# A change to a kernel

A Trainium2 kernel in raw Bass. Each change is traced through the code before it is run; then its result is given, and at the end why.

## The inputs

From the reference program:

~~~python
kernel_name = 'mk_decoder_postln_d1_seqx_r8_bb0b5a'
~~~

The reference program's inputs, by name, type and shape:

~~~text
x: float32 [16, 128, 128]
ctx_1024: float32 [16, 128, 128]
L0_attn_Wq: float32 [128, 128]
L0_attn_bq: float32 [128]
L0_attn_Wk: float32 [128, 128]
L0_attn_bk: float32 [128]
L0_attn_Wv: float32 [128, 128]
L0_attn_bv: float32 [128]
L0_attn_Wo: float32 [128, 128]
L0_attn_bo: float32 [128]
L0_attn_Weq: float32 [128, 128]
L0_attn_beq: float32 [128]
L0_attn_Wek: float32 [128, 128]
L0_attn_bek: float32 [128]
L0_attn_amp_w: float32 [16, 128]
L0_attn_amp_b: float32 [16]
L0_attn_ph_w: float32 [16, 128]
L0_attn_ph_b: float32 [16]
L0_attn_mix_w: float32 [16, 8, 8]
L0_attn_mix_b: float32 [16, 8]
L0_attn_ln_g: float32 [128]
L0_attn_ln_b: float32 [128]
L0_xattn_Wq: float32 [128, 128]
L0_xattn_bq: float32 [128]
L0_xattn_Wk: float32 [128, 128]
L0_xattn_bk: float32 [128]
L0_xattn_Wv: float32 [128, 128]
L0_xattn_bv: float32 [128]
L0_xattn_Wo: float32 [128, 128]
L0_xattn_bo: float32 [128]
L0_ffn_gate_w: float32 [16, 128]
L0_ffn_w1: float32 [16, 128, 64]
L0_ffn_w3: float32 [16, 128, 64]
L0_ffn_w2: float32 [16, 64, 128]
~~~

## The kernel

This version passes the check below. Parts that the changes do not touch are left out, as marked.

~~~python
import math
from contextlib import ExitStack
import concourse.bass as bass
from concourse import mybir
F32 = mybir.dt.float32
BF16 = mybir.dt.bfloat16
U8 = mybir.dt.uint8
ACT = mybir.ActivationFunctionType
ALU = mybir.AluOpType
AX = mybir.AxisListType
NB = 16
S = 128
D = 128
H = 16
HD = D // H
NE = 16
INTER = 64
# ... lines 18 to 24 left out
NG = H // GH
Q_PART = (0, 0, 0, 1, 1, 2)
# ... lines 27 to 29 left out
KC = NE * INTER // 128
TC = 512
NCH = NB * S // TC
# ... lines 33 to 51 left out
def slot_batch(n):
    return Batch2(n // 4, n % 4)
# ... lines 54 to 56 left out
def build(nc, a, k, out):
    with ExitStack() as ctx:
        def sb(name, shape, dt=F32):
            return ctx.enter_context(nc.sbuf_tensor(name, shape, dt))
        def sem(name):
            return ctx.enter_context(nc.semaphore(name))
        ident = sb("ident", [128, 128])
        neg_ident = sb("neg_ident", [128, 128], BF16)
# ... lines 65 to 72 stand in the diff
        bias_perm = sb("bias_perm", [7, D])
        mix_n = sb("mix_n", [128, HD])
        mix_bd_n = sb("mix_bd_n", [128, H, HD])
        mix_bd = sb("mix_bd", [128, D])
        bv_cols = sb("bv_cols", [128, 128])
# ... lines 78 to 81 left out
        gate_t = sb("gate_t", [128, NE])
# ... lines 83 to 93 left out
        x_t = sb("x_t", [128, NB * S])
        c_t = sb("c_t", [128, NB * S])
# ... lines 96 to 105 left out
        w1 = sb("w1", [128, NE * INTER])
        w3 = sb("w3", [128, NE * INTER])
        w2 = sb("w2", [128, KC, D])
        pf = sb("pf", [128, 2, 2, S])
        rest = sb("rest", [128, 2, 2, S])
        parts = [sb(f"parts{p}", [128, 2, 3, 2, S], BF16) for p in range(2)]
        stk = [sb(f"stk{p}", [128, 2, H, 2, S], BF16) for p in range(2)]
        stk2 = [stk[k % 2][:].rearrange("p a h u t -> p a (h u t)")[:, :, k // 2 * H * S:k // 2 * H * S + H * S]
                .rearrange("p a (h t) -> p a h t", t=S) for k in range(4)]
        scr1 = nc.dram_tensor("parts1_dram", (NB, 2, 3, 128, 2, S), BF16, kind="Internal").ap()
        scr2 = nc.dram_tensor("parts2_dram", (NB, 2, 3, 128, S), BF16, kind="Internal").ap()
# ... lines 117 to 120 left out
        decayed_e = sb("decayed_e", [128, 2, GH, S])
        shift = sb("shift", [128, 2, GH], BF16)
        top = sb("top", [128, 2, H], BF16)
        top_t = sb("top_t", [128, 2, S], BF16)
        prob = [sb(f"prob{p}", [128, GH, S]) for p in range(2)]
        prob_t = [sb(f"prob_t{p}", [128, GH, S]) for p in range(2)]
        prob2 = prob + prob_t
        pvs = sb("pvs", [128, NG, S])
# ... lines 129 to 137 left out
        zero_col = sb("zero_col", [128, 1])
        stats = sb("stats", [128, 2, 6])
        mv = sb("mv", [128, 2, 2])
        veps = sb("veps", [128, 2])
        rstd = sb("rstd", [128, 2])
# ... lines 143 to 154 stand in the diff
        fveps = sb("fveps", [128, 4])
        frstd = sb("frstd", [128, 4])
        fout = sb("fout", [128, 4, D])
        x1 = x_tok
        x2 = c_tok
        bank = [ctx.enter_context(nc.psum_tensor(f"bank{i}", [128, 512], F32)) for i in range(8)]
# ... lines 161 to 170 left out
        in_ffn = sem("in_ffn")
# ... lines 172 to 177 left out
        stored = sem("stored")
        class Layer:
            def __init__(self, n, kinds, spills):
# ... lines 181 to 197 left out
                self.shifted = sem(f"shifted{n}")
# ... lines 199 to 204 left out
                self.pv_ev = sem(f"pv_ev{n}")
# ... lines 206 to 214 left out
        L1, L2 = Layer(1, slice(0, 2), 1), Layer(2, slice(0, 1), 1)
# ... lines 216 to 224 left out
        turn1 = sem("turn1")
        turn1_ev = sem("turn1_ev")
        x1_out = sem("x1_out")
        v2_mm = sem("v2_mm")
        v2_ready = sem("v2_ready")
# ... lines 230 to 236 stand in the diff
        route_t = sem("route_t")
        route_ev = sem("route_ev")
        gate_mm = sem("gate_mm")
# ... lines 240 to 246 stand in the diff
        inner_g = sem("inner_g")
        frs = sem("frs")
        FT = 10
# ... lines 250 to 259 stand in the diff
            sp.dma_start(ident[:], k["ident"]).then_inc(in_const, 16)
            def load_x(c, done):
                sp.dma_start(x_tok[:, 4 * c:4 * c + 4, :],
                             a["x"][4 * c:4 * c + 4].rearrange("b t d -> t b d")).then_inc(done, 16)
            names = ["L0_attn_Wq", "L0_attn_Weq", "L0_attn_Wk", "L0_attn_Wek", "L0_attn_Wv",
                     "L0_attn_Wo", "L0_xattn_Wq", "L0_xattn_Wk", "L0_xattn_Wv", "L0_xattn_Wo"]
            for i, n in enumerate(names):
                sp.dma_start(wn[:, i, :], a[n]).then_inc(in_qk if i < 4 else in_w, 16)
                if i == 3:
                    load_x(0, in_x0)
            for c in range(1, 4):
                load_x(c, in_x)
            for c in range(4):
# ... lines 273 to 279 stand in the diff
                             a["L0_ffn_w3"].rearrange("e h i -> h e i")).then_inc(in_ffn, 16)
                sp.dma_start(w2[:], a["L0_ffn_w2"].rearrange("(c e) i h -> (e i) c h", e=2)).then_inc(in_ffn, 16)
            def spill(L, b):
                sp.wait_ge(L.low, b.n + 1)
                if L is L1:
                    sp.dma_start(scr1[bass.ds(b.n, 1)].rearrange("b a c p u t -> p (b a c) u t"),
                                 parts[b.par][:].rearrange("p a c u t -> p (a c) u t")).then_inc(L.spilled[b.par], 16)
                else:
                    sp.dma_start(scr2[bass.ds(b.n, 1)].rearrange("b a c p t -> p (b a c) t"),
                                 parts[b.par][:, :, :, 0, :].rearrange("p a c t -> p (a c) t")
                                 ).then_inc(L.spilled[b.par], 16)
            def stack(L, b):
                sp.wait_ge(L.spilled[b.par], b.pair * L.spill_step + L.spill_step)
                if L is L1:
                    if not isinstance(b.n, int) or b.n >= 2:
                        sp.wait_ge(L.scores, NG * b.n - NG)
                    stacked = L.stacked[b.par]
                else:
                    if not isinstance(b.n, int) or b.n >= 4:
                        sp.wait_ge(L.shifted, NG * b.n - 3 * NG)
                    else:
                        sp.wait_ge(L1.scores, NG * NB - (NG if b.n == 0 else 0))
                    stacked = L.stacked[b.buf]
                if L is L1:
                    src = scr1[bass.ds(b.n, 1)].rearrange("b a c (f h) u t -> a (b c) f (h u t)", h=H)
                    dst = stk[b.par][:].rearrange("p a h u t -> p a (h u t)")
                else:
                    src = scr2[bass.ds(b.n, 1)].rearrange("b a c (f h) t -> a (b c) f (h t)", h=H)
                    dst = stk2[b.buf].rearrange("p a h t -> p a (h t)")
                n = HD
                for at, reps in ((0, 3), (3, 2), (5, 1)):
                    part = Q_PART[at]
                    for r in range(reps):
                        sp.dma_start(dst[(at + r) * n:(at + r + 1) * n, 0, :], src[0, part]
                                     ).then_inc(stacked, 16)
                    sp.dma_start(dst[at * n:(at + reps) * n, 1, :],
                                 src[1, 0:reps].rearrange("c r x -> (c r) x")
                                 ).then_inc(stacked, 16)
            def pair1(p):
                for par in range(2):
# ... lines 320 to 322 left out
                    if isinstance(p, int) and p == 0:
                        sp.wait_ge(zeroed[par], 1)
# ... lines 325 to 328 left out
            with sp.Fori(1, NB // 2 - 1) as p:
# ... lines 330 to 335 left out
                        spill(L2, b.back(-1))
                    stack(L2, b)
            spill(L2, Batch2(0, 0))
            quad2(0)
# ... lines 340 to 348 stand in the diff
            def rows(dst, src):
                n = src.shape[0]
                pool.dma_start(dst, src.unsqueeze(0).broadcast_to([128, n])).then_inc(in_rows, 16)
            for r, n in enumerate(("L0_attn_bq", "L0_attn_beq", "L0_attn_bk", "L0_attn_bek", "L0_xattn_bq",
                                   "L0_xattn_bk", "L0_attn_bv")):
                pool.dma_start(bias_rows[r:r + 1, :], a[n].unsqueeze(0)).then_inc(in_bias, 16)
# ... lines 355 to 363 left out
            pool.memset(stk[1][:].rearrange("p a h u t -> p (a h u t)").bitcast(F32), 0.0).then_inc(zeroed[1], 1)
# ... lines 365 to 369 left out
            def remainder(L, b):
# ... lines 371 to 373 left out
                pool.tensor_tensor(rest[:, :, L.kinds, :], pf[:, :, L.kinds, :], parts[b.par][:, :, 0, L.kinds, :],
                                   ALU.subtract).then_inc(L.rest, 1)
            def lowest(L, b):
                pool.wait_ge(L.mid, b.n + 1)
                with nc.allow_low_precision(reason="the third of three parts"):
                    pool.tensor_tensor(parts[b.par][:, :, 2, L.kinds, :], rest[:, :, L.kinds, :],
                                       parts[b.par][:, :, 1, L.kinds, :], ALU.subtract).then_inc(L.low, 1)
            def mix_values(b):
# ... lines 382 to 385 left out
                row = vsz[:, bass.ds(b.n, 1), :].rearrange("p b n -> p (b n)")
                val = row[:, 0:D]
                sup = row[:, D:2 * D].rearrange("p (h f) -> p h f", f=HD)
                c1 = coef[:, 0, bass.ds(b.n, 1), :].rearrange("p b h -> p (b h)").unsqueeze(2)
                c2 = coef[:, 1, bass.ds(b.n, 1), :].rearrange("p b h -> p (b h)").unsqueeze(2)
                ma = mixa[:].rearrange("p (h f) -> p h f", f=HD)
                mb = mixb[:].rearrange("p (h f) -> p h f", f=HD)
                pool.tensor_tensor(ma, sup, c1.broadcast_to([128, H, HD]), ALU.mult).then_inc(L1.v_step, 1)
                pool.tensor_tensor(mb[:, :, 1:HD], sup[:, :, 0:HD - 1], c2.broadcast_to([128, H, HD - 1]),
                                   ALU.mult).then_inc(L1.v_step, 1)
                pool.tensor_tensor(mb[:, :, 0:1], sup[:, :, HD - 1:HD], c2, ALU.mult).then_inc(L1.v_step, 1)
# ... lines 397 to 401 left out
            def inverse_root(b, which):
# ... lines 403 to 416 left out
                pool.tensor_tensor(neg_bias[:, c], neg_mean[:, c], rstd[:, c], ALU.mult).then_inc(root[which], 1)
            def gain_and_sum(b):
                pool.wait_ge(centre, b.n + 1)
                pool.tensor_tensor(gained[:], centred[:], ln_g[:], ALU.mult).then_inc(gain, 1)
# ... lines 421 to 425 left out
            def power(L, b, which, step, per, steps):
                pool.wait_ge(L.tail, b.n * steps + step)
# ... lines 428 to 454 left out
            pool.tensor_tensor(xb_all[:], x_tok[:], bo1[:].unsqueeze(1).broadcast_to([128, NB, D]),
                               ALU.add).then_inc(pool_set, 1)
            pool.tensor_tensor(xl_all[:], x_tok[:], ln_b[:].unsqueeze(1).broadcast_to([128, NB, D]),
# ... lines 458 to 461 left out
            with pool.Fori(3, 6) as p:
                pair1(p)
            pair1(6)
            def residual_bias(lo, hi):
                pool.wait_ge(x1_out, hi)
                pool.tensor_tensor(xb_all[:, lo:hi, :], x1[:, lo:hi, :],
                                   bo2[:].unsqueeze(1).broadcast_to([128, hi - lo, D]), ALU.add).then_inc(xb2, 1)
            def values2(b):
# ... lines 470 to 474 left out
                pool.tensor_copy(vmix[b.par][:, :, 0, :],
                                 v2_all[:, bass.ds(b.n, 1), :].rearrange("p b (h f) -> p (b h) f", f=HD)
                                 ).then_inc(L2.v_ready, 1)
            def slot2(b):
                if b.back(5).live:
                    power(L2, b.back(5), 0, 4, 1, TAIL2)
                if b.back(-3).live:
                    remainder(L2, b.back(-3))
                if b.back(1).live:
                    values2(b.back(1))
                if b.back(-3).live:
                    lowest(L2, b.back(-3))
# ... lines 487 to 498 left out
            slot2(slot_batch(0))
            slot1(9, 0)
            slot2(slot_batch(1))
            residual_bias(8, 12)
            slot1(9, 1)
            slot2(slot_batch(2))
            slot1(10, 0)
            slot2(slot_batch(3))
            residual_bias(12, NB)
            slot2(slot_batch(4))
# ... lines 509 to 519 stand in the diff
                if not isinstance(b.n, int) or b.n >= 1:
                    pe.wait_ge(L.proj_ev, b.n * 2)
                    if decayed:
                        pe.wait_ge(L.ent_ev, b.n * 2)
                    elif not isinstance(b.n, int) or b.n >= 5:
                        pe.wait_ge(L.top_t_ev, b.n - 4)
                xt = x_t[:, bass.ds(b.n * S, S)]
                if decayed:
                    for side in range(2):
                        for ent in range(2):
                            m = pe.matmul(bank[6][:, 256 * side + 128 * ent:256 * side + 128 * ent + 128],
                                          wqk1[:, side, ent, :, :].rearrange("p f h -> p (f h)"),
                                          xt, start=True, stop=True)
                else:
                    pe.matmul(bank[6][:, 0:128], xw_t[:, 0, :], xt, start=True, stop=True)
                    m = pe.matmul(bank[6][:, 128:256], xw_t[:, 1, :], c_t[:, bass.ds(b.n * S, S)],
                                  start=True, stop=True)
                m.then_inc(L.proj_done, 1)
            def score(b, g):
# ... lines 539 to 543 left out
                for j in range(GH):
                    m = pe.matmul(bank[g % 2][:, 128 * j:128 * j + 128], stk[b.par][:, 0, GH * g + j, 0, :],
                                  stk[b.par][:, 1, GH * g + j, 0, :], start=(j == 0), stop=True,
# ... lines 547 to 549 left out
                for j in range(GH):
                    m = pe.matmul(bank[2][:, 128 * j:128 * j + 128], stk[b.par][:, 0, GH * g + j, 1, :],
                                  stk[b.par][:, 1, GH * g + j, 1, :], start=True, stop=True)
                m.then_inc(L1.scores, 1)
            def subtract_max(b, g):
                u = b.n * NG + g
                pe.wait_ge(L1.maxed, u + 1)
                pe.matmul(bank[g % 2][:].rearrange("p (h t) -> p h t", h=GH), neg_ident[:],
                          shift[:, g % 2, :].unsqueeze(2).broadcast_to([128, GH, S]),
                          start=False, stop=True, skip_group_check=True).then_inc(L1.shifted, 1)
            def turn(b, g):
# ... lines 561 to 564 left out
                for j in range(GH):
                    t = pe.transpose(bank[3][:, 128 * j:128 * j + 128], prob[g % 2][:, j, :], ident[:])
# ... lines 567 to 587 left out
            def score_t(b, g):
# ... lines 589 to 602 left out
                m.then_inc(L2.shifted, 1)
            def weigh(L, b, g):
# ... lines 605 to 611 left out
                if g == 0:
                    pe.wait_ge(L.v_ready, b.n + 1)
                    if not isinstance(b.n, int) or b.n >= 2:
                        pe.wait_ge(L.pv_ev, b.n - 1)
# ... lines 616 to 620 left out
            def to_tokens(L, b, steps, read):
                pe.wait_ge(L.pv_ev, b.n + 1)
# ... lines 623 to 629 left out
            def turn_out(L, b):
                pe.wait_ge(L.normed, b.n + 1)
                pe.transpose(bank[7][:, 0:128], attn_o[:], ident[:]).then_inc(L.o_t, 1)
# ... lines 633 to 680 left out
            def slot2(bb):
                for g in range(NG):
                    unit2(bb, g)
# ... lines 684 to 688 left out
            pe.wait_ge(dve_set, DV_BIAS)
            pe.transpose(bank[3][:, 128:135], bias_perm[:], ident[0:7, 0:7])
            pe.transpose(bank[3][:, 135:142], bias_rows[:], ident[0:7, 0:7]).then_inc(pe_set, 1)
# ... lines 692 to 697 left out
            pe.wait_ge(dve_set, DV_QK)
# ... lines 699 to 707 left out
            pe.transpose(bank[2][:, 256:304], gates_n[:], ident[0:48, 0:48]).then_inc(pe_set, 1)
            project(L1, Batch(0, 1), True)
            pe.wait_ge(dve_set, DV_MIX)
            pe.transpose(bank[3][:, 0:128], mix_bd_n[:].rearrange("p h f -> p (h f)"), ident[:]).then_inc(pe_set, 1)
# ... lines 712 to 714 left out
            pe.wait_ge(dve_set, DV_SUP)
# ... lines 716 to 718 left out
            pe.wait_ge(dve_set, DV_WALL)
            pe.wait_ge(act_set, 4)
            for b in range(NB):
                if b >= 4:
                    pe.wait_ge(dve_set, DV_WALL + b - 3)
# ... lines 724 to 728 left out
            for c in range(4):
                pe.wait_ge(act_set, c + 2)
                for j in range(4):
                    t = pe.transpose(bank[C_BANK[c]][:, 128 * j:128 * j + 128], c_tok[:, 4 * c + j, :], ident[:])
# ... lines 733 to 735 left out
            def turn_chunk(x, c, to, done):
                for j in range(4):
                    t = pe.transpose(bank[to][:, 128 * j:128 * j + 128], x[:, 4 * c + j, :], ident[:])
                t.then_inc(done, 1)
# ... lines 740 to 766 left out
                turn_chunk(x1, c, 1, turn1)
            def logits(lo, hi, to):
                for b in range(lo, hi):
                    m = pe.matmul(bank[to][:, NE * (b - lo):NE * (b - lo) + NE], x_t[:, 128 * b:128 * b + 128],
# ... lines 771 to 781 stand in the diff
                    pe.wait_ge(L2.tail, 4 * TAIL2)
                    turn_chunk(x2, 0, 1, turn2)
                if n == 13:
                    pe.wait_ge(turn2_ev, 1)
# ... lines 786 to 794 left out
            with pe.Fori(2, 6) as p:
# ... lines 796 to 801 left out
            for n in range(NB + 1, NB + 3):
                for g in range(NG):
# ... lines 804 to 808 left out
                    unit2(slot_batch(n - NB - 1), g)
# ... lines 810 to 815 left out
            slot2(slot_batch(2))
            slot2(slot_batch(3))
            turn_x1(3)
            with pe.Fori(1, 3) as q:
                for i4 in range(4):
                    slot2(Batch2(q, i4))
            for n in range(12, NB + 3):
# ... lines 823 to 832 stand in the diff
                xt = x_t[:, bass.ds(c * TC, TC)]
                if late:
                    pe.wait_ge(silu, u - 1)
                pe.matmul(bank[kk % 2][:], w1[:, 128 * kk:128 * kk + 128], xt, start=True, stop=True
# ... lines 837 to 850 stand in the diff
                    m = pe.matmul(bank[6][:, 128 * t:128 * t + 128], actt[kk % 2][:, 128 * t:128 * t + 128],
                                  w2[:, kk, :], start=(kk == 0 and t == 0), stop=(kk == KC - 1),
                                  skip_group_check=True)
                m.then_inc(down, 1)
            def chunk(c):
                for kk in range(KC):
                    up(c, kk)
                    if kk >= 1:
                        down_product(c, kk - 1)
                    elif not isinstance(c, int) or c >= 1:
                        down_product(c - 1, KC - 1)
                    if isinstance(c, int):
                        route_second(c, kk)
            def route_second(c, kk):
                if (c, kk) == (0, 0):
                    slot2(slot_batch(NB + 3))
                if (c, kk) == (0, 2):
                    pe.wait_ge(L2.tail, NB * TAIL2)
                    turn_chunk(x2, 2, 7, turn2)
                if (c, kk) == (0, 3):
                    pe.wait_ge(turn2_ev, 3)
                    turn_chunk(x2, 3, 7, turn2)
# ... lines 873 to 883 stand in the diff
        @block.scalar
        def _(act):
            act.dma_start(decay[:], k["decay"]).then_inc(in_feat, 16)
            act.dma_start(mix_n[:], a["L0_attn_mix_w"].rearrange("h o d -> (h o) d")).then_inc(in_small, 16)
# ... lines 888 to 890 left out
            def take_projection(L, b, decayed):
# ... lines 892 to 895 left out
                at = 256 if decayed else 128
# ... lines 897 to 899 left out
                act.activation(pf[:, 1, 0, :], bank[6][:, at:at + 128], ACT.Identity,
                               bias=bias_t[:, col:col + 1]).then_inc(L.proj_ev, 1)
            def high(L, b, decayed):
# ... lines 903 to 907 left out
                act.copy(parts[b.par][:, :, 0, L.kinds, :], pf[:, :, L.kinds, :]).then_inc(L.high, 1)
            def middle(L, b):
                act.wait_ge(L.rest, b.n + 1)
                act.copy(parts[b.par][:, :, 1, L.kinds, :], rest[:, :, L.kinds, :]).then_inc(L.mid, 1)
            def exponent(L, b, g):
                u = b.n * NG + g
                act.wait_ge(L.shifted, u + 1)
# ... lines 915 to 918 left out
            def exponent2(b, g):
                u = b.n * NG + g
                act.wait_ge(L2.shifted, u + 1)
# ... lines 922 to 928 left out
            def take_top(b):
# ... lines 930 to 932 left out
                if not isinstance(b.n, int) or b.n >= 2:
                    act.wait_ge(L2.shifted, NG * b.n - NG)
                act.copy(top_t[0:H, b.par, :], bank[6][0:H, 256:256 + S // 2].bitcast(BF16)).then_inc(L2.top_t_ev, 1)
            def take_turned(L, b, g):
# ... lines 937 to 940 left out
                act.copy(prob_t[g % 2][:].rearrange("p h t -> p (h t)"), bank[3][:]).then_inc(L.turned_ev, 1)
            def take_pv(L, b):
# ... lines 943 to 947 left out
                act.copy(pvs[:].rearrange("p g t -> p (g t)"), bank[4 + b.par][:]).then_inc(L.pv_ev, 1)
            def take_out(L, b):
# ... lines 950 to 954 left out
                act.copy(attn_ot[:], bank[7][:, 0:128]).then_inc(L.o_t_ev, 1)
# ... lines 956 to 991 left out
            def unit2(bb, g):
# ... lines 993 to 998 left out
                if isinstance(bb.n, int) and (bb.n, g) == (15, 0):
                    route_exponent(0, NB // 2, 2)
# ... lines 1001 to 1008 left out
            def slot2(bb):
                for g in range(NG):
                    unit2(bb, g)
            def take_x(c):
                act.wait_ge(pe_set, PE_X[c])
                act.copy(x_t[:, 512 * c:512 * c + 512], bank[X_BANK[c]][:]).then_inc(act_set, 1)
            def take_c(c):
                act.wait_ge(pe_set, PE_C + c + 1)
                act.copy(c_t[:, 512 * c:512 * c + 512], bank[C_BANK[c]][:]).then_inc(act_set, 1)
            take_x(0)
            act.wait_ge(dve_set, DV_COLS)
# ... lines 1020 to 1028 left out
            act.wait_ge(dve_set, DV_WALL + NB)
# ... lines 1030 to 1039 left out
            def take_chunk(c, frm, made, done):
                act.wait_ge(made, c + 1)
                act.copy(x_t[:, 512 * c:512 * c + 512], bank[frm][:]).then_inc(done, 1)
            def begin2(n, g):
# ... lines 1044 to 1049 left out
                if n in (14, 15, 16):
                    b = Batch2(0, n - 14)
                    if g == 0:
                        take_projection(L2, b, False)
                    if g == 1:
                        high(L2, b, False)
                    if g == 3:
# ... lines 1057 to 1064 stand in the diff
            def route_first(n):
                if n in (12, 13):
                    take_chunk(n - 12, 1, turn2, turn2_ev)
                if n == 17:
                    take_shares(0, 1)
# ... lines 1070 to 1072 left out
            with act.Fori(3, 6) as p:
# ... lines 1074 to 1079 left out
            for n in range(NB + 1, NB + 3):
                for g in range(NG):
                    unit1(Batch(n // 2, n % 2), g)
                    unit2(slot_batch(n - NB - 1), g)
                take_chunk(n - NB, 1, turn1, turn1_ev)
            for n in range(NB + 3, NB + 5):
                for g in range(NG):
                    unit1(Batch(n // 2, n % 2), g)
                    unit2(slot_batch(n - NB - 1), g)
            norm_x1(Batch(NB // 2 - 1, 1))
            take_chunk(3, 1, turn1, turn1_ev)
            with act.Fori(1, 3) as q:
                for i4 in range(4):
                    slot2(Batch2(q, i4))
            for n in range(12, NB + 3):
                slot2(slot_batch(n))
                route_first(n)
            def gate(c, kk):
# ... lines 1098 to 1104 stand in the diff
                if kk == 0:
                    slot2(slot_batch(NB + 3))
# ... lines 1107 to 1116 stand in the diff
        @block.vector
        def _(dve):
            made = [0]
            def step(ins):
                made[0] += 1
                ins.then_inc(dve_set, 1)
                return made[0]
# ... lines 1124 to 1127 left out
            def entangled(b):
# ... lines 1129 to 1132 left out
                dve.tensor_scalar(pf[:, 0, 1, :], bank[6][:, 128:256], bias_t[:, 1:2], SCALE * ENT, ALU.add, ALU.mult
# ... lines 1134 to 1136 left out
            dve.memset(stk[0][:].rearrange("p a h u t -> p (a h u t)").bitcast(F32), 0.0).then_inc(zeroed[0], 1)
            step(dve.memset(half_pi[:], math.pi / 2))
            dve.memset(top_t[:].rearrange("p a t -> p (a t)").bitcast(F32), 0.0).then_inc(zeroed[2], 1)
            dve.wait_ge(in_bias, 7 * 16)
            n = step(dve.tensor_copy(bias_perm[:].rearrange("r (f h) -> r f h", h=H),
                                     bias_rows[:].rearrange("r (h f) -> r f h", f=HD)))
            assert n == DV_BIAS
            dve.wait_ge(pe_set, PE_QK)
            for i in range(4):
                n = step(dve.tensor_copy(wqk1[:, i // 2, i % 2, :, :],
                                         bank[0][:, 128 * i:128 * i + 128].rearrange("p (h f) -> p f h", f=HD)))
            assert n == DV_QK
            dve.wait_ge(pe_set, PE_BIAS)
            step(dve.tensor_copy(bias_t[:, 0:6], bank[3][:, 128:134]))
            n = step(dve.tensor_copy(bias_t[:, 6:7], bank[3][:, 141:142]))
            after(n)
            step(dve.tensor_scalar(bias_q[:, 0:1], bias_t[:, 0:1], SCALE, None, ALU.mult))
            n = step(dve.tensor_scalar(bias_q[:, 1:2], bias_t[:, 4:5], SCALE, None, ALU.mult))
            assert n == DV_COLS
            dve.wait_ge(in_small, 5 * 16)
# ... lines 1157 to 1163 stand in the diff
            entangled(Batch(0, 0))
            dve.wait_ge(in_const, 16)
            step(dve.tensor_scalar(neg_ident[:], ident[:], -1.0, None, ALU.mult))
            step(dve.tensor_copy(ident_bf[:], ident[:]))
            dve.wait_ge(pe_set, PE_W - 1)
            step(dve.tensor_copy(wall[:, 0:D], bank[1][:, 0:128]))
            step(dve.tensor_copy(wo_t[:], bank[1][:, 128:256]))
            for i in range(2):
                step(dve.tensor_copy(xw_t[:, i, :].rearrange("p (f h) -> p f h", h=H),
                                     bank[1][:, 256 + 128 * i:384 + 128 * i].rearrange("p (h f) -> p f h", f=HD)))
            dve.wait_ge(pe_set, PE_W)
            step(dve.tensor_copy(xw_t[:, 2:4, :].rearrange("p a n -> p (a n)"), bank[2][:, 0:256]))
            step(dve.tensor_copy(wall[:, 2 * D:VSZ], bank[2][:, 256:288]))
            step(dve.tensor_copy(gate_t[:], bank[2][:, 288:304]))
            dve.wait_ge(pe_set, PE_MIX)
            n = step(dve.tensor_copy(mix_bd[:], bank[3][:, 0:128]))
            assert n == DV_SUP
            entangled(Batch(0, 1))
            dve.wait_ge(in_rows, 9 * 16)
            step(dve.tensor_copy(row_bias[:, 0:D], row_in[:, 0:D]))
            step(dve.tensor_copy(row_bias[:, 2 * D:VSZ], row_in[:, 2 * D:VSZ]))
            dve.wait_ge(pe_set, PE_SUP)
            step(dve.tensor_copy(wall[:, D:2 * D], bank[0][:, 0:128]))
            n = step(dve.tensor_tensor(row_bias[:, D:2 * D], bank[0][:, 128:256], row_in[:, D:2 * D], ALU.add))
            assert n == DV_WALL
            entangled(Batch(1, 0))
            after(n)
            for b in range(NB):
                dve.wait_ge(pe_set, PE_VSZ + b + 1)
                n = step(dve.tensor_tensor(vsz[:, b, :], bank[b % 4][:, 0:VSZ], row_bias[:], ALU.add))
# ... lines 1194 to 1196 left out
            for p in range(2):
                n = step(dve.memset(bank[4 + p][:], 0.0))
            assert n == DV_END
            def mixing_factors():
                dve.wait_ge(gate_step, 5)
                dve.tensor_scalar(ph_t[:, 5], ph_t[:, 0], SUP / 2, SUP / 2, ALU.mult, ALU.add).then_inc(gate_step, 1)
                dve.tensor_tensor(ph_t[:, 3], ph_t[:, 2], ph_t[:, 2], ALU.mult).then_inc(gate_step, 1)
                dve.wait_ge(gate_step, 7)
                dve.tensor_tensor(ph_t[:, 4], ph_t[:, 2], ph_t[:, 4], ALU.mult).then_inc(gate_step, 1)
                dve.tensor_scalar(ph_t[:, 3], ph_t[:, 3], -2.0, 1.0, ALU.mult, ALU.add).then_inc(gate_step, 1)
                dve.wait_ge(gate_step, 9)
                dve.tensor_tensor(ph_t[:, 1], ph_t[:, 4], ph_t[:, 5], ALU.mult).then_inc(gate_step, 1)
                dve.tensor_tensor(coef[:, 0], ph_t[:, 3], ph_t[:, 5], ALU.mult).then_inc(gate_step, 1)
                dve.wait_ge(gate_step, 11)
                dve.tensor_scalar(coef[:, 1], ph_t[:, 1], 2.0, None, ALU.mult).then_inc(gate_step, 1)
            def pick(L, b, g):
# ... lines 1213 to 1217 left out
                dve.tensor_tensor(decayed_e[:, g % 2], bank[2][:].rearrange("p (h t) -> p h t", h=GH),
                                  decay[:].unsqueeze(1).broadcast_to([128, GH, S]), ALU.mult).then_inc(L.picked, 1)
            def maximum(b, g):
                u = b.n * NG + g
                dve.wait_ge(L1.picked, u + 1)
                if not isinstance(u, int) or u >= 2:
                    dve.wait_ge(L1.shifted, u - 1)
# ... lines 1225 to 1240 left out
            def divide(L, b):
# ... lines 1242 to 1249 left out
                dve.tensor_tensor(attn_o[:].rearrange("p (h f) -> p h f", f=HD), o[:, :, 0:HD],
                                  rden[:].unsqueeze(2).broadcast_to([128, H, HD]), ALU.mult).then_inc(L.normed, 1)
# ... lines 1252 to 1267 left out
            def norm_out(L, b, which, src, dst, steps, need):
                dve.wait_ge(L.rstd, need)
                dve.tensor_scalar(dst[:, bass.ds(b.n, 1), :].rearrange("p b n -> p (b n)"), src,
                                  mv[:, which, 0:1], rstd[:, which:which + 1],
                                  ALU.subtract, ALU.mult).then_inc(L.tail, 1)
# ... lines 1273 to 1281 left out
            def add_residual(b):
# ... lines 1283 to 1285 left out
                dve.tensor_tensor(res[:], bank[7][:, 128:256],
                                  xb_all[:, bass.ds(b.n, 1), :].rearrange("p b n -> p (b n)"),
# ... lines 1288 to 1298 left out
            def normalise(b):
# ... lines 1300 to 1303 left out
                dve.tensor_tensor(attn_o[:].rearrange("p (h f) -> p h f", f=HD), o[:, :, 0:HD],
                                  rden[:].unsqueeze(2).broadcast_to([128, H, HD]), ALU.mult).then_inc(L1.normed, 1)
# ... lines 1306 to 1336 left out
            def unit2(bb, g):
# ... lines 1338 to 1343 left out
                if g == 0 and bb.back(4).live:
                    divide(L2, bb.back(4))
                if g == 1 and bb.back(5).live:
                    c = bb.back(5)
# ... lines 1348 to 1354 stand in the diff
                    unit2(bb, g)
            def values(c):
                dve.wait_ge(v2_mm, c + 1)
                dve.tensor_tensor(v2_all[:, 4 * c:4 * c + 4, :],
                                  bank[6][:].rearrange("p (b n) -> p b n", b=4),
                                  bv2[:].unsqueeze(1).broadcast_to([128, 4, D]), ALU.add).then_inc(v2_ready, 1)
# ... lines 1361 to 1365 left out
            with dve.Fori(3, 6) as p:
# ... lines 1367 to 1375 left out
            for n in range(NB + 1, NB + 5):
                for g in range(NG):
                    unit1(n // 2, n % 2, g)
                    unit2(slot_batch(n - NB - 1), g)
            done = [0]
            def rstep(ins):
                done[0] += 1
                ins.then_inc(route, 1)
                dve.wait_ge(route, done[0])
            def route_stage(n, lo, hi, at):
                def by_expert(t):
                    return t.unsqueeze(2).broadcast_to([128, hi - lo, NE])
                r = [rt[:, i, lo:hi, :] for i in range(8)]
                q = [rsm[:, i, lo:hi] for i in range(4)]
                if n == 0:
                    lg = bank[at][:, 0:(hi - lo) * NE].rearrange("p (b e) -> p b e", e=NE)
                    dve.wait_ge(route_mm, 1 if lo == 0 else 2)
                    rstep(dve.tensor_reduce(q[0], lg, AX.X, ALU.max))
                    rstep(dve.tensor_tensor(r[0], lg, by_expert(q[0]), ALU.subtract))
                elif n == 1:
                    dve.wait_ge(route_exp, 1 if lo == 0 else 2)
                    for b in range(lo, hi):
                        last = dve.max(r8[:, b, :], rt[:, 1, b, :])
                    rstep(last)
                    fourth = r8[:, lo:hi, TOPK - 1:TOPK].broadcast_to([128, hi - lo, NE])
                    rstep(dve.tensor_tensor(r[2], r[1], fourth, ALU.is_gt))
                    rstep(dve.tensor_tensor(r[3], r[1], fourth, ALU.is_equal))
                elif n == 2:
                    rstep(dve.tensor_reduce(q[1], r[2], AX.X, ALU.add))
                    rstep(dve.tensor_scalar(q[2], q[1], -1.0, float(TOPK), ALU.mult, ALU.add))
                    scan(r, 3, 1, 4)
                elif n == 3:
                    scan(r, 4, 2, 5)
                    scan(r, 5, 4, 4)
                elif n == 4:
                    scan(r, 4, 8, 5)
                    rstep(dve.tensor_tensor(r[6], r[5], by_expert(q[2]), ALU.is_le))
                elif n == 5:
# ... lines 1414 to 1437 stand in the diff
            for n in range(13, NB + 3):
# ... lines 1439 to 1455 stand in the diff
                    dve.wait_ge(down, c * KC + KC)
                    dve.tensor_tensor(fres[:], bank[6][:].rearrange("p (b n) -> p b n", b=4),
                                      x2[:, bass.ds(c * 4, 4), :], ALU.add).then_inc(ftail, 1)
                    dve.wait_ge(ftail, at + 1)
# ... lines 1460 to 1465 left out
                    dve.wait_ge(ftail, at + 5)
                    dve.tensor_scalar(fveps[:], fmv[:, :, 1], EPS, None, ALU.add).then_inc(ftail, 1)
                else:
                    dve.wait_ge(frs, c + 1)
                    if not isinstance(c, int) or c >= 1:
                        dve.wait_ge(stored, c * 16)
                    for t in range(4):
                        dve.tensor_scalar(fout[:, t, :], fres[:, t, :], fmv[:, t, 0:1], frstd[:, t:t + 1],
                                          ALU.subtract, ALU.mult).then_inc(ftail, 1)
            def chunk(c):
                for kk in range(KC):
                    glu_step(c, kk)
                    if isinstance(c, int) and (c, kk) == (0, 0):
                        b = slot_batch(NB - 1)
                        residual(L2, b, TAIL2)
                        moments(L2, b, 0, res[:], TAIL2, 1)
                    if isinstance(c, int) and (c, kk) == (0, 1):
                        norm_out(L2, slot_batch(NB - 1), 0, res[:], x2, TAIL2, NB)
                    if kk in (1, 3) and (not isinstance(c, int) or c >= 1):
                        finish(c - 1, kk // 2)
                    if isinstance(c, int) and (c, kk) in ROUTE_AT:
                        route_stage(ROUTE_AT.index((c, kk)), NB // 2, NB, 7)
            chunk(0)
            chunk(1)
            with dve.Fori(2, NCH) as c:
                chunk(c)
            finish(NCH - 1, 0)
            finish(NCH - 1, 1)
_OUTS = [((NB, S, D), "float32")]
def kernel(**inputs):
    import numpy as _np
    import concourse.bacc as _bacc
    from concourse import mybir as _mybir
# ... lines 1499 to 1514 stand in the diff
    for name in inputs:
        v = _np.ascontiguousarray(inputs[name])
        arrays[f"in_{name}_dram"] = v
        args[name] = nc.dram_tensor(f"in_{name}_dram", v.shape, _mybir.dt.from_np(v.dtype), kind="ExternalInput").ap()
    for name, v in consts.items():
        v = _np.ascontiguousarray(v.astype(_np.float32))
        arrays[f"const_{name}_dram"] = v
        kargs[name] = nc.dram_tensor(f"const_{name}_dram", v.shape, _mybir.dt.from_np(v.dtype), kind="ExternalInput").ap()
    outs = []
    for i, (shape, dtype) in enumerate(_OUTS):
        outs.append(nc.dram_tensor(f"out_{i}_dram", shape, _mybir.dt.from_np(_np.dtype(dtype)), kind="ExternalOutput").ap())
# ... lines 1526 to 1528 left out
~~~

## The check

Each version is built for the chip and then run in the instruction-level simulator with its race detector on. The run must end, and the outputs must be finite and agree with the reference within bounds. A version can fail by a data race, a semaphore race, a deadlock, NaN or inf, wrong values, a read of memory that it has not written, or a refusal by the build. The simulator fills memory that was never written with NaN and refuses most reads of bytes that still belong to an earlier tile. The race detector takes semaphore waits and drains, with what follows from them, as order. Queue order serves between TensorE's matmuls and transposes, except in the row-tile case below; on another engine it does not order a compute instruction's write after an earlier compute instruction's read, whatever the distance. It also counts as data races, when nothing orders them, two engines on one PSUM bank and 32-partition quadrant, reads included; two matmuls from different row tiles of one tiling mode into one bank and quadrant; and two Pool instructions in which different Q7 cores both read or both write the same 16 partitions, the cores being counted from each operand's start partition. A wait on an engine's compute instruction covers its earlier compute instructions. Most reads of SBUF or PSUM bytes last written under another tensor's name are refused, padding included.

## Change 1, to the kernel above

~~~diff
--- before.py
+++ after.py
@@ -65,8 +65,6 @@
         ident_bf = sb("ident_bf", [128, 128], BF16)
         decay = sb("decay", [128, S])
         head_mask = sb("head_mask", [128, H])
-        sel_f = sb("sel_f", [128, KC, 128])
-        sel = sb("sel", [128, KC, 128], BF16)
         wn = sb("wn", [128, 10, D])
         gates_n = sb("gates_n", [48, D])
         bias_rows = sb("bias_rows", [7, D])
@@ -143,12 +141,14 @@
         rt = vsz[:].rearrange("p b n -> p (b n)")[:, 0:8 * NB * NE].rearrange("p (a b e) -> p a b e", a=8, b=NB)
         r8 = sb("r8", [128, NB, 8])
         rsm = sb("rsm", [128, 4, NB])
-        s3 = sb("s3", [128, NB, 3, NE], BF16)
-        st = sb("st", [128, NB * S], BF16)
+        shares = sb("shares", [128, 2, NE, NB // 2])
+        shares_t = sb("shares_t", [128, 2, S])
+        shares_dram = nc.dram_tensor("shares_dram", (2, NE, NB // 2 * S), F32, kind="Internal").ap()
         scratch = stk[0][:].rearrange("p a h u t -> p (a h u t)").bitcast(F32)
         sg = [scratch[:, TC * p:TC * p + TC] for p in range(2)]
         h1 = [scratch[:, TC * (2 + p):TC * (3 + p)] for p in range(2)]
         actt = [scratch[:, TC * (4 + p):TC * (5 + p)] for p in range(2)]
+        share = [stk[1][:].rearrange("p a h u t -> p (a h u t)").bitcast(F32)[:, TC * kk:TC * kk + TC] for kk in range(KC)]
         fres = sb("fres", [128, 4, D])
         fstats = sb("fstats", [128, 4, 6])
         fmv = sb("fmv", [128, 4, 2])
@@ -230,7 +230,8 @@
         xb2 = sem("xb2")
         turn2 = sem("turn2")
         turn2_ev = sem("turn2_ev")
-        sel_ready = sem("sel_ready")
+        shares_out = sem("shares_out")
+        shared = [sem(f"shared{kk}") for kk in range(KC)]
         route_mm = sem("route_mm")
         route = sem("route")
         route_exp = sem("route_exp")
@@ -240,7 +241,7 @@
         up_mm = sem("up_mm")
         silu = sem("silu")
         glu = sem("glu")
-        glu_s = sem("glu_s")
+        weighted = sem("weighted")
         down = sem("down")
         ftail = sem("ftail")
         fst = sem("fst")
@@ -250,10 +251,10 @@
         PE_QK, PE_BIAS, PE_W, PE_MIX, PE_SUP, PE_VSZ, PE_C = 1, 2, 5, 6, 10, 10, 26
         PE_V2 = PE_C + 4
         PE_X = (3, 7, 8, 9)
-        DV_BIAS, DV_QK, DV_COLS, DV_MIX, DV_SUP, DV_WALL = 2, 6, 10, 11, 24, 28
+        DV_BIAS, DV_QK, DV_COLS, DV_MIX, DV_SUP, DV_WALL = 2, 6, 10, 11, 23, 27
         DV_END = DV_WALL + NB + 2
         X_BANK, C_BANK = (4, 5, 7, 4), (5, 7, 4, 5)
-        RT_S3 = 27
+        RT_STEPS = 22
         block = ctx.enter_context(nc.Block())
         @block.sync
         def _(sp):
@@ -273,7 +274,6 @@
                 sp.dma_start(c_tok[:, 4 * c:4 * c + 4, :],
                              a["ctx_1024"][4 * c:4 * c + 4].rearrange("b t d -> t b d")).then_inc(in_c, 16)
             def load_ffn():
-                sp.dma_start(sel_f[:], k["sel"].rearrange("p (c m) -> p c m", c=KC)).then_inc(in_ffn, 16)
                 sp.dma_start(w1[:].rearrange("p (e i) -> p e i", e=NE),
                              a["L0_ffn_w1"].rearrange("e h i -> h e i")).then_inc(in_ffn, 16)
                 sp.dma_start(w3[:].rearrange("p (e i) -> p e i", e=NE),
@@ -340,9 +340,32 @@
             with sp.Fori(1, 3) as q:
                 quad2(q)
             quad2(3)
-            with sp.Fori(0, NCH) as c:
+            def spill_shares(half):
+                sp.wait_ge(route_ev, half + 1)
+                sp.dma_start(shares_dram[half].rearrange("e (b t) -> (e b) t", t=S), shares_t[:, half, :]
+                             ).then_inc(shares_out, 16)
+                sp.wait_ge(shares_out, half * 16 + 16)
+            def load_share(c, kk):
+                if c >= 1:
+                    sp.wait_ge(weighted, (c - 1) * KC + kk + 1)
+                at = TC * (c % 2)
+                for e in range(2):
+                    sp.dma_start(share[kk][INTER * e:INTER * e + INTER, :],
+                                 shares_dram[c // 2, 2 * kk + e, at:at + TC].unsqueeze(0).broadcast_to([INTER, TC])
+                                 ).then_inc(shared[kk], 16)
+            def store(c):
                 sp.wait_ge(ftail, c * FT + FT)
-                sp.dma_start(out[bass.ds(c * 4, 4)].rearrange("b t d -> t b d"), fout[:]).then_inc(stored, 16)
+                sp.dma_start(out[c * 4:c * 4 + 4].rearrange("b t d -> t b d"), fout[:]).then_inc(stored, 16)
+            spill_shares(0)
+            sp.wait_ge(L2.shifted, NG * NB)
+            for c in range(NCH):
+                for kk in range(KC):
+                    load_share(c, kk)
+                if c == 1:
+                    spill_shares(1)
+                if c >= 1:
+                    store(c - 1)
+            store(NCH - 1)
             sp.wait_ge(stored, 16 * NCH)
         @block.gpsimd
         def _(pool):
@@ -509,11 +532,29 @@
             with pool.Fori(1, 3) as q:
                 for i4 in range(1, 5):
                     slot2(Batch2(q, 0).back(-i4))
-            for n in range(13, NB + 5):
+            for n in range(13, NB + 4):
                 slot2(slot_batch(n))
-            with pool.Fori(0, NCH) as c:
+            def weight(c, kk):
+                u = c * KC + kk
+                pool.wait_ge(shared[kk], c * 32 + 32)
+                pool.wait_ge(silu, u + 1)
+                if not isinstance(u, int) or u >= 2:
+                    pool.wait_ge(glu, u - 1)
+                pool.tensor_tensor(h1[kk % 2], sg[kk % 2], share[kk], ALU.mult).then_inc(weighted, 1)
+            def final_root(c):
                 pool.wait_ge(ftail, c * FT + 6)
                 pool.tensor_tensor(frstd[:], fveps[:], minus_half[:, 0:4], ALU.pow).then_inc(frs, 1)
+            def chunk(c):
+                for kk in range(KC):
+                    weight(c, kk)
+                    if isinstance(c, int) and (c, kk) == (0, 0):
+                        slot2(slot_batch(NB + 4))
+                    if kk == 2 and (not isinstance(c, int) or c >= 1):
+                        final_root(c - 1)
+            chunk(0)
+            with pool.Fori(1, NCH) as c:
+                chunk(c)
+            final_root(NCH - 1)
         @block.tensor
         def _(pe):
             def project(L, b, decayed):
@@ -771,11 +812,9 @@
                                   gate_t[:], start=True, stop=True)
                 m.then_inc(route_mm, 1)
             def turn_shares(half, to):
-                pe.wait_ge(route, (half + 1) * RT_S3)
-                for j in range(NB // 2):
-                    t = pe.transpose(bank[to][0:48, 64 * j:64 * j + 64].bitcast(BF16),
-                                     s3[:, NB // 2 * half + j, :, :].rearrange("p a e -> p (a e)"), ident_bf[:])
-                t.then_inc(route_t, 1)
+                pe.wait_ge(route, (half + 1) * RT_STEPS)
+                pe.transpose(bank[to][:, 0:128], shares[:, half, :, :].rearrange("p e b -> p (e b)"), ident[:]
+                             ).then_inc(route_t, 1)
             def route_first(n):
                 if n == 12:
                     pe.wait_ge(turn1_ev, 4)
@@ -823,10 +862,7 @@
                 slot2(slot_batch(n))
                 route_first(n)
             pe.wait_ge(L2.exped, NG * NB)
-            pe.wait_ge(L2.pv_ev, NB)
-            pe.wait_ge(route_ev, 1)
-            pe.wait_ge(in_ffn, 4 * 16)
-            pe.wait_ge(sel_ready, 1)
+            pe.wait_ge(in_ffn, 3 * 16)
             def up(c, kk):
                 u = c * KC + kk
                 late = not isinstance(u, int) or u >= 2
@@ -837,14 +873,11 @@
                           ).then_inc(gate_mm, 1)
                 if late:
                     pe.wait_ge(glu, u - 1)
-                pe.matmul(bank[2 + kk % 2][:], w3[:, 128 * kk:128 * kk + 128], xt, start=True, stop=True)
-                if late:
-                    pe.wait_ge(glu_s, u - 1)
-                pe.matmul(bank[4 + kk % 2][:], sel[:, kk, :], st[:, bass.ds(c * TC, TC)], start=True, stop=True
+                pe.matmul(bank[2 + kk % 2][:], w3[:, 128 * kk:128 * kk + 128], xt, start=True, stop=True
                           ).then_inc(up_mm, 1)
             def down_product(c, kk):
                 u = c * KC + kk
-                pe.wait_ge(glu_s, u + 1)
+                pe.wait_ge(glu, u + 1)
                 if kk == 0 and (not isinstance(c, int) or c >= 1):
                     pe.wait_ge(ftail, c * FT - FT + 1)
                 for t in range(4):
@@ -873,11 +906,10 @@
                 if (c, kk) == (0, 4):
                     pe.wait_ge(turn2_ev, 4)
                     logits(NB // 2, NB, 7)
-                if (c, kk) == (1, 7):
+                if (c, kk) == (1, 5):
                     turn_shares(1, 7)
             chunk(0)
             chunk(1)
-            pe.wait_ge(route_ev, 2)
             with pe.Fori(2, NCH) as c:
                 chunk(c)
             down_product(NCH - 1, KC - 1)
@@ -1057,8 +1089,7 @@
                         middle(L2, b)
             def take_shares(half, frm):
                 act.wait_ge(route_t, half + 1)
-                act.copy(st[0:48, 1024 * half:1024 * half + 1024], bank[frm][0:48, :].bitcast(BF16)
-                         ).then_inc(route_ev, 1)
+                act.copy(shares_t[:, half, :], bank[frm][:, 0:128]).then_inc(route_ev, 1)
             def route_exponent(lo, hi, steps):
                 act.wait_ge(route, steps)
                 act.activation(rt[:, 1, lo:hi, :], rt[:, 0, lo:hi, :], ACT.Exp).then_inc(route_exp, 1)
@@ -1098,7 +1129,7 @@
                 u = c * KC + kk
                 act.wait_ge(gate_mm, u + 1)
                 if not isinstance(u, int) or u >= 2:
-                    act.wait_ge(glu, u - 1)
+                    act.wait_ge(weighted, u - 1)
                 act.activation(sg[kk % 2], bank[kk % 2][:], ACT.Silu).then_inc(silu, 1)
             for kk in range(KC):
                 gate(0, kk)
@@ -1107,10 +1138,11 @@
                 if kk in (2, 3):
                     take_chunk(kk, 7, turn2, turn2_ev)
                 if kk == 5:
-                    route_exponent(NB // 2, NB, RT_S3 + 2)
+                    route_exponent(NB // 2, NB, RT_STEPS + 2)
             for kk in range(KC):
                 gate(1, kk)
-            take_shares(1, 7)
+                if kk == 5:
+                    take_shares(1, 7)
             with act.Fori(2, NCH) as c:
                 for kk in range(KC):
                     gate(c, kk)
@@ -1157,7 +1189,6 @@
             n = step(dve.tensor_tensor(mix_bd_n[:], mix_n[:].unsqueeze(1).broadcast_to([128, H, HD]),
                                        head_mask[:].unsqueeze(2).broadcast_to([128, H, HD]), ALU.mult))
             assert n == DV_MIX
-            step(dve.memset(st[:], 0.0))
             n = step(dve.memset(bv_cols[:], 1.0))
             after(n)
             step(dve.tensor_scalar(bv_cols[:], bv_cols[:], bias_t[:, 6:7], None, ALU.mult))
@@ -1348,7 +1379,7 @@
                     norm_out(L2, c, 0, res[:], x2, TAIL2, c.n + 1)
                 if g == 3 and bb.back(4).live:
                     moments(L2, bb.back(4), 0, res[:], TAIL2, 1)
-                if n in (15, 16):
+                if n in (15, 16) and NG * (n - 15) + g < 7:
                     route_stage(NG * (n - 15) + g, 0, NB // 2, 1)
             def slot2(bb):
                 for g in range(NG):
@@ -1414,24 +1445,17 @@
                     rstep(dve.tensor_tensor(r[6], r[6], r[3], ALU.mult))
                     rstep(dve.tensor_tensor(r[6], r[6], r[2], ALU.add))
                     rstep(dve.tensor_tensor(r[6], r[6], r[1], ALU.mult))
-                elif n == 6:
+                else:
                     rstep(dve.tensor_reduce(q[3], r[6], AX.X, ALU.add))
                     rstep(dve.reciprocal(q[3], q[3]))
-                    rstep(dve.tensor_tensor(r[7], r[6], by_expert(q[3]), ALU.mult))
-                else:
-                    rstep(dve.tensor_copy(s3[:, lo:hi, 0, :], r[7]))
-                    rstep(dve.tensor_tensor(r[0], r[7], s3[:, lo:hi, 0, :], ALU.subtract))
-                    rstep(dve.tensor_copy(s3[:, lo:hi, 1, :], r[0]))
-                    rstep(dve.tensor_tensor(r[1], r[0], s3[:, lo:hi, 1, :], ALU.subtract))
-                    rstep(dve.tensor_copy(s3[:, lo:hi, 2, :], r[1]))
+                    rstep(dve.tensor_tensor(shares[:, lo // (NB // 2)].rearrange("p e b -> p b e"), r[6],
+                                            by_expert(q[3]), ALU.mult))
             def scan(r, src, sh, dst):
                 rstep(dve.tensor_copy(r[dst][:, :, 0:sh], r[src][:, :, 0:sh]))
                 rstep(dve.tensor_tensor(r[dst][:, :, sh:NE], r[src][:, :, sh:NE], r[src][:, :, 0:NE - sh], ALU.add))
             dve.wait_ge(xb2, 1)
             slot2(slot_batch(4))
             dve.wait_ge(xb2, 3)
-            dve.wait_ge(in_ffn, 4 * 16)
-            dve.tensor_copy(sel[:], sel_f[:]).then_inc(sel_ready, 1)
             with dve.Fori(1, 3) as q:
                 for i4 in range(1, 5):
                     slot2(Batch2(q, 0).back(-i4))
@@ -1439,17 +1463,15 @@
                 slot2(slot_batch(n))
             divide(L2, slot_batch(NB - 1))
             norm_out(L2, slot_batch(NB - 2), 0, res[:], x2, TAIL2, NB - 1)
-            assert done[0] == RT_S3, done[0]
-            ROUTE_AT = [(0, 5), (0, 6), (0, 7), (1, 0), (1, 2), (1, 4), (1, 5), (1, 6)]
+            assert done[0] == RT_STEPS, done[0]
+            ROUTE_AT = [(0, 5), (0, 6), (0, 7), (1, 0), (1, 1), (1, 2), (1, 3)]
             def glu_step(c, kk):
                 u = c * KC + kk
                 dve.wait_ge(up_mm, u + 1)
-                dve.wait_ge(silu, u + 1)
-                dve.tensor_tensor(h1[kk % 2], bank[2 + kk % 2][:], sg[kk % 2], ALU.mult).then_inc(glu, 1)
-                dve.wait_ge(glu, u + 1)
+                dve.wait_ge(weighted, u + 1)
                 if not isinstance(u, int) or u >= 2:
                     dve.wait_ge(down, u - 1)
-                dve.tensor_tensor(actt[kk % 2], bank[4 + kk % 2][:], h1[kk % 2], ALU.mult).then_inc(glu_s, 1)
+                dve.tensor_tensor(actt[kk % 2], bank[2 + kk % 2][:], h1[kk % 2], ALU.mult).then_inc(glu, 1)
             def finish(c, part):
                 at = c * FT
                 if part == 0:
@@ -1499,16 +1521,10 @@
     from concourse.bass_utils import run_bass_kernel_spmd as _run
     pos = _np.arange(S, dtype=_np.float64)
     p = _np.arange(128)
-    sel = _np.zeros((128, KC, 128))
-    for c in range(KC):
-        for e in range(2):
-            for part in range(3):
-                sel[NE * part + 2 * c + e, c, INTER * e:INTER * e + INTER] = 1.0
     consts = {
         "ident": _np.eye(128),
         "decay": _np.exp(-DECAY * _np.abs(pos[:, None] - pos[None, :])),
         "head_mask": (p[:, None] // HD == _np.arange(H)[None, :]),
-        "sel": sel.reshape(128, -1),
     }
     nc = _bacc.Bacc("TRN2", target_bir_lowering=False, num_devices=1)
     arrays, args, kargs = {}, {}, {}
~~~

### Trace

1. Hunks in order.
- `sel_f`, `sel`, `s3`, `st` go; `shares`, `shares_t`, DRAM `shares_dram` and eight `share[kk]` views of `stk[1]` come.
- Semaphores: `sel_ready`, `glu_s` out; `shares_out`, `shared[0..7]`, `weighted` in.
- Constants: `DV_SUP` 23, `DV_WALL` 27, `RT_STEPS` 22.
- SP: no `sel` load; new `spill_shares`, `load_share`, static stores.
- Pool: `slot2(slot_batch(NB + 4))` moves into chunk 0; new `weight`; `final_root` moves into the chunks.
- PE: one fp32 transpose in `turn_shares`; waits on `pv_ev`, `route_ev` and `sel_ready` go; `in_ffn` 48; the bank 4/5 matmul goes; `turn_shares(1, 7)` moves to (1,5).
- ACT: `take_shares` copies [128,128]; `gate` waits on `weighted`; the second `take_shares` follows gate(1,5).
- DVE: one memset fewer, seven routing stages, one product per glu step. The host `sel` goes.

2. Space and views. `stk[1]` holds 2*16*2*128 = 8192 bf16, or 4096 fp32; KC = 8 views of 512 fill exactly 4096. `stk[0]` uses 6*512 = 3072. Removed bytes (4096+2048+1536+4096) exceed the added 1024+1024. Semaphores grow by 8; the Trainium skill gives 256 per core, and the printed declarations do not suggest a total near that.

3. Counts. One `step` is removed between `DV_MIX` = 11 and `DV_SUP`, so 24→23 and 28→27 agree. Routing steps: stage 0 has 2, stage 1 has 3, stage 2 has 2+2, stage 3 has 4, stage 4 has 2+1, stage 5 has 3, and the last has 3: 22. The old count was 19+3+5 = 27, which confirms the 19. Stages 0..6 run for n=15 (0..3) and n=16 (4..6, cut by `< 7`). `ROUTE_AT` has seven entries. The second exponent waits for 24, which is stage 0 of the second half.

4. Layout. `shares[:, lo // (NB // 2)]` is [128,16,8], viewed as b,e to match `r[6]` [128,8,16]. The transpose input has free index e*8+b, so partition e*8+b of `shares_t` holds 128 tokens. `"e (b t) -> (e b) t"` has strides 1024 and 128, which merge. A load reads expert 2kk+e at 512*(c%2) of half c//2 into 64 partitions; `w1` columns 128kk.. hold experts 2kk and 2kk+1, 64 each. The values are right. All 128 partitions of each view are written by the two DMAs, under the name of `stk[1]`.

5. Is `stk[1]` free when the first load arrives? Layer 2 batches 13 and 15 live there. `sp.wait_ge(L2.shifted, NG * NB)` waits for 64, incremented by the last matmul of `score_t`; PE matmuls complete in order, so its operand reads are over. Closed.

6. Is `shared[kk]` sound with two DMAs on it? Pool waits for c*32+32, the full count of both. The c+1 loads wait for `weighted` (c)*8+kk+1, which comes after Pool's wait and read. c=0: 32; c=2: 96; c=3: 128. No partial count can pass. DRAM: `spill_shares` waits on `shares_out` 16, then 32, before the matching loads; chunks 2 and 3 read half 1 only.

7. Elementwise ring. Unit u: ACT writes `sg[u%2]` after `weighted` ≥ u-1, so Pool's read by u-2 is done. Pool writes `h1[u%2]` after `glu` ≥ u-1, so the DVE read is done. DVE writes `actt` after `down` ≥ u-1. PE rewrites bank 0/1 after `silu` ≥ u-1 and bank 2/3 after `glu` ≥ u-1. `down_product` waits `glu` ≥ u+1. DVE has `up_mm` and `weighted` before its read. Units 0 and 1 write `stk[0]` after `gate_mm`, itself behind the PE's layer 2 reads. Pool operands are all SBUF, which suits an engine without PSUM access; the DVE op has one PSUM input.

8. Does dropping `pe.wait_ge(route_ev, 1)` expose bank 1? ACT reads it in `take_shares(0, 1)` at n=17, and up(0,1) writes it with no silu wait. DVE's `divide` for batch b sits in slot b+4, and `turn_out` waits on `L.normed`, so PE turns batch 14 in slot 18. The ACT copy `take_out(14)` must follow that, in ACT slot 18, after `route_first(17)`. The PE's output product of batch 14 needs `attn_ot`, so it waits on that copy within slot 18, as nothing but slot 19 follows and that serves batch 15. A wait on an engine's compute instruction covers its earlier compute instructions, so `take_shares` is over. The waiting line itself is left out; the dependence follows from the printed data flow.

9. Dropping `pv_ev` ≥ 16: it guarded banks 4/5, which the FFN no longer writes. Banks 0, 2 and 3 keep `L2.exped` 64; bank 1 is the case of step 8. `down_product(0, 0)` writes bank 6 after `glu` 1.

10. Deadlock in chunk 0. Pool: weight(0,0), then slot 20, waiting for tail 15*TAIL2+4. DVE: glu(0,0), then residual and moments of batch 15, needing PE slot 19, issued after up(0,0), and ACT slot 19, after gate(0,0). None needs weight(0,1). Then rstd 16 arrives, weight(0,1), glu(0,1), `norm_out`; PE at (0,2) gets its tail. Logits at (0,4) precede stage 0 at (0,5), and ACT's exponent follows gate(0,5). It progresses.

11. Chunk 1. PE's down(0,7) gives `down` 8; DVE finish(0,0) after glu(1,1) raises `ftail` to 6; Pool `final_root(0)` follows weight(1,2), and finish(0,1) at kk=3 finds `frs` 1. Stage 6 ends at (1,3), so `route` 44 is there for PE at (1,5); ACT copies after gate(1,5). SP has issued all chunk 1 loads (last needs `weighted` 8) before waiting for `route_ev` 2. Bank 7 has no later writer.

12. Stores. store(0) follows spill_shares(1) and needs `ftail` 10. finish(1,1) in chunk 2 waits `stored` 16, and store(0) precedes all chunk 2 loads. store(1) needs `ftail` 20, reached at DVE (2,3), whose units use chunk 2 loads already issued. Chunk 3 loads come after it and need `weighted` up to 24. finish(2,1) waits 32, finish(3,1) waits 48; store(3) is last. No cycle.

13. `frstd`: Pool's write for c waits `ftail` 10c+6, beyond the 10c that ended the previous reads. `in_ffn` at 48 matches three remaining loads.

14. Weighing: nothing found fails. The riskiest access is the first write of bank 1 after its old wait was removed, held by the slot 18 dependence on `attn_ot`; next is the load over `stk[1]`, closed by `sp.wait_ge(L2.shifted, NG * NB)`. The forecast is a pass, with the residual risk in lines left out.

Verdict before the run: it passes the check (chance of passing: 83 in 100).

### Result

The version passed the check.

## Why change 1 passed

A near version deadlocked:

~~~text
DeadlockException: Deadlock detected!
simulate(): machine quiescent with 42 timeline(s) still parked — deadlock:
  core 0 I-1408: parked on SemWait { wait: SyncWait { sync_type: semaphore, id: 183, ant_name: Some("tail2"), wait_mode: sem_ge_imm, wait_value: Some(79), wait_reg: None }, receive_overhead_ns: 35 }
  core 0 I-4263: parked on SemWait { wait: SyncWait { sync_type: semaphore, id: 223, ant_name: Some("glu"), wait_mode: sem_ge_imm, wait_value: Some(1), wait_reg: None }, receive_overhead_ns: 29 }
[cut]
~~~

From that version to this one:

~~~diff
--- before.py
+++ after.py
@@ -533,5 +533,5 @@
                 for i4 in range(1, 5):
                     slot2(Batch2(q, 0).back(-i4))
-            for n in range(13, NB + 5):
+            for n in range(13, NB + 4):
                 slot2(slot_batch(n))
             def weight(c, kk):
@@ -548,4 +548,6 @@
                 for kk in range(KC):
                     weight(c, kk)
+                    if isinstance(c, int) and (c, kk) == (0, 0):
+                        slot2(slot_batch(NB + 4))
                     if kk == 2 and (not isinstance(c, int) or c >= 1):
                         final_root(c - 1)
~~~

The easiest place to break was Pool's order at the start of the feed-forward part. `weight` is now a link in every unit: DVE's `glu_step` waits on `weighted`, and Pool also owes layer 2 its last slot. For `slot_batch(NB + 4)`, slot 20, `power(L2, b.back(5), 0, 4, 1, TAIL2)` serves batch 15 and waits on `L2.tail`.

The near version ran that slot inside `for n in range(13, NB + 5)`, before `weight(0, 0)`. Its message shows a wait on `tail2` for 79, which is 15*5+4, so `TAIL2` is 5. DVE makes those steps in `residual` and `moments`, which `chunk(0)` issues only after `glu_step(0, 0)`. That step waits for `weighted` 1, and Pool was still parked ahead of it. The other printed wait, `glu` for 1, is likely PE's `down_product(0, 0)`. The message cuts off the remaining parked instructions, so the DVE link comes from the code.

Here the range ends at `NB + 4`, and `slot2(slot_batch(NB + 4))` follows `weight(0, 0)`. `weighted` reaches 1, DVE passes its first product and raises `tail2`, and Pool finishes the slot before `weight(0, 1)`. The deciding rule is in-order issue on each engine, taken from the code's order and the message.

On a chip. No chip run of this version is shown, and a pass in the simulator leaves that open.

The trace in hindsight. The forecast was right. Step 10 decided it: it walked Pool, DVE, PE and ACT through chunk 0 and found that none of the work for batch 15 that Pool's slot 20 waits for needs `weight(0, 1)`. The threshold it wrote as 15*TAIL2+4 is the 79 of the message. 

Step 8 rests on left-out lines for `take_out` and the output product, as it says. Step 14 ranked the bank 1 write and the load over `stk[1]` as riskiest and left out Pool's slot order, the place where the near version broke. The pass settles, for the simulator, the doubts about bank 1, the `stk[1]` reuse and the semaphore total.

To carry over. When an engine gains a step that another engine's loop now waits on, check that no older slot queued ahead of that step waits for work which the other engine issues only after its first trip.
